# A change to a kernel

A Trainium2 kernel in raw Bass. Each change is traced through the code before it is run; then its result is given, and at the end why.

## The inputs

From the reference program:

~~~python
kernel_name = 'mk_conv_attn_hybrid_d4_conv_nchw512_r4_017889'
~~~

The reference program's inputs, by name, type and shape:

~~~text
x: float32 [8, 128, 16, 16]
L0_conv_Wq: float32 [16, 128]
L0_conv_bq: float32 [16]
L0_conv_Wk: float32 [16, 128]
L0_conv_bk: float32 [16]
L0_conv_Wv: float32 [128, 128]
L0_conv_bv: float32 [128]
L0_conv_gamma: float32 [1]
L0_conv_Wf: float32 [128, 128]
L0_conv_bn_w: float32 [128]
L0_conv_bn_b: float32 [128]
L0_conv_bn_mean: float32 [128]
L0_conv_bn_var: float32 [128]
L1_conv_Wq: float32 [64, 128]
L1_conv_bq: float32 [64]
L1_conv_Wk: float32 [64, 128]
L1_conv_bk: float32 [64]
L1_conv_Wv: float32 [128, 128]
L1_conv_bv: float32 [128]
L1_conv_Ws: float32 [16, 128]
L1_conv_bs: float32 [16]
L1_conv_We: float32 [16, 128]
L1_conv_be: float32 [16]
L2_attn_Wq: float32 [128, 128]
L2_attn_bq: float32 [128]
L2_attn_Wk: float32 [128, 128]
L2_attn_bk: float32 [128]
L2_attn_Wv: float32 [128, 128]
L2_attn_bv: float32 [128]
L2_attn_Wo: float32 [128, 128]
L2_attn_bo: float32 [128]
L2_ffn_gate_w: float32 [128, 8]
L2_ffn_gate_b: float32 [8]
L2_ffn_w1: float32 [8, 128, 512]
L2_ffn_b1: float32 [8, 512]
L2_ffn_w2: float32 [8, 512, 128]
L2_ffn_b2: float32 [8, 128]
L3_attn_Wq: float32 [128, 128]
L3_attn_Wkv: float32 [128, 256]
L3_attn_Wo: float32 [128, 128]
L3_attn_bo: float32 [128]
L3_ffn_router_w: float32 [128, 8]
L3_ffn_w1: float32 [8, 128, 256]
L3_ffn_w2: float32 [8, 256, 128]
L3_ffn_w3: float32 [8, 128, 256]
~~~

## The kernel

This version passes the check below. Parts that the changes do not touch are left out, as marked.

~~~python
from contextlib import ExitStack
import numpy as np
import concourse.bass as bass
from concourse import mybir
F32 = mybir.dt.float32
F32R = mybir.dt.float32r
BF16 = mybir.dt.bfloat16
ALU = mybir.AluOpType
ACT = mybir.ActivationFunctionType
AX = mybir.AxisListType
P = 128
B = 8
N = 256
S = N // P
T = B * N
# ... lines 16 to 22 left out
CH = 512
NCH = T // CH
BLK = B * P
# ... lines 26 to 31 left out
PACK = [
    ("Wqk0", 3 * KD), ("Wv0", P), ("Wf0", P), ("W1", 2 * QK1 + P + KD), ("We1", KD), ("ident", P),
    ("bv0", 1), ("bn_w", 1), ("bn_b", 1), ("bn_mean", 1), ("bn_var", 1), ("bq0", 1), ("bk0", 1), ("be1", 1),
    ("gamma", 1), ("bv2", 1), ("bias1", 2 * QK1 + P + KD),
# ... lines 36 to 46 left out
class Chain:
    def __init__(self, engine, sem):
        self.engine, self.sem, self.base, self.n, self.total = engine, sem, None, 0, 0
    def done(self, ins):
        ins.then_inc(self.sem, 1)
        self.n += 1
        return ins
    def wait(self):
        if self.base is None:
            self.engine.wait_ge(self.sem, self.total + self.n)
        else:
            self.engine.wait_ge(self.sem, self.base + self.n)
# ... lines 59 to 65 left out
def build(nc, a, out):
    ctx = ExitStack()
    with ctx:
        def sb(name, shape, dt=F32):
            return ctx.enter_context(nc.sbuf_tensor(name, shape, dt))
        def sem(name):
            return ctx.enter_context(nc.semaphore(name))
        ps = ctx.enter_context(nc.psum_tensor("ps", [P, 8, CH], F32))
# ... lines 74 to 76 left out
        def wc(name, lo=0, hi=None, rows=P):
            x, y = AT[name]
            return w[0:rows, x + lo:(y if hi is None else x + hi)]
        ident = wc("ident")
# ... lines 81 to 101 left out
        s_w, s_w2, s_id = sem("packed_loaded"), sem("rest_loaded"), sem("identb_ready")
        s_set_pe, s_set_v, s_set_p = sem("setup_pe"), sem("setup_dve"), sem("setup_pool")
        s_rot = sem("rotated_ready")
        dve_s, pool_s = sem("dve_steps"), sem("pool_steps")
        L = B // 2
        xs = own("xs", [P, L, CH])
# ... lines 108 to 110 left out
        q0 = own("q0", [KD, L, CH])
        k0 = own("k0", [KD, L, CH])
# ... lines 113 to 117 left out
        x1 = own("x1", [P, L, CH])
        pr1 = own("pr1", [P, L, 4, 272])
        ke1 = own("ke1", [KD, L, CH])
# ... lines 121 to 127 left out
        x2 = own("x2", [P, L, CH])
        names = ("xs0 xs1 xs2 xs3 qkp qk0 vtp vt0 ep nm ex an atp at0a at0v fp x1 prp pr kep ke z ez vd e1p nm1 ex1 a1 "
                 "a1p aT1 vp x2 tp tdone").split()
        m = {n: sem("l01_" + n) for n in names}
        block = room.enter_context(nc.Block())
        chv, chp = Chain(None, dve_s), Chain(None, pool_s)
        def ln_moments(dve, ch, halves, images=range(B)):
            for s in halves:
                for b in images:
                    k = dve.bn_stats(stats[:, s, b, :], t[:, s, b, :])
            ch.done(k)
            ch.wait()
            for s in halves:
                for b in images:
                    k = dve.bn_aggr(mv[:, s, b, :], stats[:, s, b, :])
            ch.done(k)
        KB2, QB2, VB2, OTB2, FB2, LB2 = 0, 4, (2, 4), 6, (2, 0), 4
# ... lines 145 to 169 left out
        def _(pool):
# ... lines 171 to 175 left out
            chp.done(pool.tensor_scalar(bn_s[:], wc("bn_var"), BN_EPS, None, ALU.add))
            chp.wait()
            chp.done(pool.tensor_tensor(bn_inv[:], bn_s[:], halfs[:, 0:1], ALU.pow))
            chp.wait()
            pool.tensor_tensor(bn_s[:], wc("bn_w"), bn_inv[:], ALU.mult).then_inc(s_set_p, 1)
            pool.wait_ge(s_w2, 16)
            pool.wait_ge(m["an"], L)
            for dst, plain, swapped in ((wb2, "Wqkv2", "Wqk2r"), (bb2, "bqk2", "bqk2r")):
                for i, (c_, s_) in enumerate((("cosq", "sinq"), ("cosk", "sink"))):
                    def heads(name):
                        return wc(name, i * P, (i + 1) * P).rearrange("p (h d) -> p h d", h=H)[:, None].to_broadcast([P, B, H, DH])
                    def angle(name):
                        return wc(name).rearrange("p (b d) -> p b d", b=B)[:, :, None].to_broadcast([P, B, H, DH])
# ... lines 189 to 194 left out
                    chp.wait()
                    chp.done(pool.tensor_tensor(o, o, turned, ALU.add))
                    chp.wait()
            pool.sem_inc(s_rot, 1)
        @block.tensor
        def _(pe):
            pe.wait_ge(s_w, 16)
            pe.matmul(ps[:, 0, 0:P], wc("Wv0"), wc("Wf0"), start=True, stop=True)
            pe.matmul(ps[:, 0, P:P + 1], wc("Wf0"), wc("bv0"), start=True, stop=True).then_inc(s_set_pe, 1)
            pe.wait_ge(s_set_v, 2)
            def keep_busy(bank, n):
                for _ in range(n):
                    pe.matmul(bank, ident, w[:, 0:CH], start=True, stop=True)
            def projections(p):
                pe.wait_ge(m[f"xs{p}"], 16)
                pe.matmul(bank(p, 0)[0:3 * KD], wc("Wqk0"), xs[:, p, :], start=True, stop=True).then_inc(m["qkp"], 1)
# ... lines 211 to 213 left out
            def energies(p):
# ... lines 215 to 220 left out
                x.then_inc(m["ep"], 1)
            def transposes(p):
                if p == 0:
                    pe.wait_ge(m["ex"], 4)
                    keep_busy(bank(0, 0), 2)
# ... lines 226 to 232 left out
            def fused(p):
                pe.wait_ge(m["at0a"], p + 1)
                pe.wait_ge(m["at0v"], p + 1)
                for b in range(2):
                    o = bank(p, 0)[:, b * N:(b + 1) * N]
                    pe.matmul(o, wc("Wf0"), xs[:, p, b * N:(b + 1) * N], start=True, stop=False)
# ... lines 239 to 241 left out
            def projections1(half):
                def step(p):
# ... lines 244 to 246 left out
                    for c in range(2):
                        at = (2 * half + c) * P
                        x = pe.matmul(bank(p, c)[:, 0:272], x1[:, p, at:at + P], wc("W1"), start=True, stop=True)
                    x.then_inc(m["prp"], 1)
                return step
            def keys1(p):
                pe.wait_ge(m["pr"], L + p + 1)
                pe.matmul(bank(p, 0)[0:KD], wc("We1"), x1[:, p, :], start=True, stop=True).then_inc(m["kep"], 1)
# ... lines 255 to 279 left out
            pe.wait_ge(s_rot, 1)
# ... lines 281 to 283 left out
        def _(act):
            act.wait_ge(s_set_v, 3)
            act.preload_act_table(ACT.Exp)
            def queries_keys(p):
                act.wait_ge(m["qkp"], p + 1)
                act.activation(q0[:, p, :], bank(p, 0)[0:KD], ACT.Identity, bias=wc("bq0", rows=KD)).then_inc(m["qk0"], 1)
                act.activation(k0[:, p, :], bank(p, 0)[2 * KD:3 * KD], ACT.Identity, bias=wc("bk0", rows=3 * KD)[2 * KD:]).then_inc(m["qk0"], 1)
            def exponentials(p):
                act.wait_ge(m["nm"], p + 1)
                for c in range(4):
                    act.activation(A0[:, p, c, :], bank(p, c // 2)[:, (c % 2) * N:(c % 2 + 1) * N], ACT.Exp,
                                   bias=nm0[:, p, c:c + 1], accum_out=sm0[:, p, c:c + 1]).then_inc(m["ex"], 1)
            def copy(p):
                act.wait_ge(m["atp"], 2 * p + 1)
                act.activation(AT0[:, p, 0:2, :], bank(p, 0).rearrange("p (a b) -> p a b", a=2), ACT.Copy).then_inc(m["at0a"], 1)
            def norm_relu(p):
                act.wait_ge(m["fp"], p + 1)
                act.activation(x1[:, p, :], bank(p, 0), ACT.Relu, bias=bn_t[:], scale=bn_s[:]).then_inc(m["x1"], 1)
            def keys1(p):
                act.wait_ge(m["kep"], p + 1)
                act.activation(ke1[:, p, :], bank(p, 0)[0:KD], ACT.Identity, bias=wc("be1", rows=KD)).then_inc(m["ke"], 1)
# ... lines 305 to 307 left out
            def exponentials1(p):
                act.wait_ge(m["nm1"], p + 1)
                for b in range(2):
                    act.activation(a1[:, p, b, :], bank(p, 1)[:, b * KD:(b + 1) * KD], ACT.Exp, bias=nm1[:, p, b:b + 1],
                                   accum_out=sm1[:, p, b:b + 1]).then_inc(m["ex1"], 1)
            def tokens(p):
                act.wait_ge(m["tp"], p + 1)
                act.activation(t[:, :, 2 * p:2 * p + 2, :].rearrange("p s b c -> p b s c"),
                               bank(p, 1).rearrange("p (b s c) -> p b s c", b=2, s=2), ACT.Copy).then_inc(m["tdone"], 1)
# ... lines 317 to 320 left out
        def _(dve):
# ... lines 322 to 325 left out
            dve.tensor_scalar(gM[:], ps[:, 0, 0:P], wc("gamma"), None, ALU.mult).then_inc(s_set_v, 1)
            dve.tensor_scalar(bn_t[:], ps[:, 0, P:P + 1], wc("gamma"), wc("bn_mean"), ALU.mult, ALU.subtract).then_inc(s_set_v, 1)
            dve.wait_ge(s_set_p, 1)
            dve.wait_ge(s_set_v, 2)
            dve.tensor_scalar(bn_t[:], bn_t[:], bn_s[:], wc("bn_b"), ALU.mult, ALU.add).then_inc(s_set_v, 1)
# ... lines 331 to 333 left out
            def maxima(p):
                dve.wait_ge(m["ep"], p + 1)
                dve.tensor_reduce(nm0[:, p, :], banks(p).rearrange("p a (i n) -> p (a i) n", i=2), AX.X, ALU.max,
                                  negate=True).then_inc(m["nm"], 1)
            def normalise(p):
                dve.wait_ge(m["ex"], 4 * p + 4)
                chv.done(dve.reciprocal(sm0[:, p, :], sm0[:, p, :]))
                chv.wait()
# ... lines 342 to 345 left out
            def projected1(half):
                def step(p):
                    dve.wait_ge(m["prp"], L * half + p + 1)
                    dve.tensor_tensor(pr1[:, p, 2 * half:2 * half + 2], banks(p)[:, :, 0:272],
                                      wc("bias1")[:, None].to_broadcast([P, 2, 272]), ALU.add).then_inc(m["pr"], 1)
                return step
            def gate_sums(p):
                dve.wait_ge(m["pr"], L + p + 1)
                chv.done(dve.tensor_tensor(qk1[:, p], pr1[:, p, :, 0:QK1], pr1[:, p, :, QK1:2 * QK1], ALU.mult))
                chv.wait()
                dve.tensor_reduce(g1[:, p, :], qk1[:, p], AX.X, ALU.add).then_inc(m["z"], 1)
            def gate(p):
                dve.wait_ge(m["ez"], p + 1)
                chv.done(dve.tensor_scalar(g1[:, p, :], g1[:, p, :], 1.0, None, ALU.add))
                chv.wait()
                chv.done(dve.reciprocal(g1[:, p, :], g1[:, p, :]))
                chv.wait()
# ... lines 363 to 367 left out
            def normalise1(p):
                dve.wait_ge(m["ex1"], 2 * p + 2)
                chv.done(dve.reciprocal(sm1[:, p, :], sm1[:, p, :]))
                chv.wait()
# ... lines 372 to 375 left out
            def attended1(p):
                dve.wait_ge(m["vp"], p + 1)
                dve.tensor_tensor(x2[:, p, :], x1[:, p, :], bank(p, 0), ALU.add).then_inc(m["x2"], 1)
            def moments(p):
                dve.wait_ge(m["tdone"], p + 1)
                ln_moments(dve, chv, range(S), (2 * p, 2 * p + 1))
# ... lines 382 to 385 left out
        lnT = sb("lnT", [P, S, BLK])
        xH = sb("xH", [P, T], F32R)
        xL = sb("xL", [P, T], F32R)
# ... lines 389 to 395 left out
        oT2 = own("oT2", [P, S, BLK])
        ln = {n: sem("ln_" + n) for n in "var rst nrm".split()}
        def ln_variance(dve, ch, s):
            ch.wait()
            dve.tensor_scalar(var[:, s, :], mv[:, s, :, 1], LN_EPS, None, ALU.add).then_inc(ln["var"], 1)
        def ln_pool(pool, n, s):
            pool.wait_ge(ln["var"], S * n + s + 1)
            pool.tensor_tensor(rstd[:, s, :], var[:, s, :], halfs[:], ALU.pow).then_inc(ln["rst"], 1)
        def ln_apply(dve, n, s):
            dve.wait_ge(ln["rst"], S * n + s + 1)
            for b in range(B):
                k = dve.tensor_scalar(xc[:, s, b, :], t[:, s, b, :], mv[:, s, b, 0:1], rstd[:, s, b:b + 1], ALU.subtract, ALU.mult)
            k.then_inc(ln["nrm"], 1)
        def add_bias(pool, n, name, done):
            for s in range(S):
                pool.wait_ge(ln["nrm"], S * n + s + 1)
                ts = t[:, s]
                pool.tensor_tensor(ts, ts, wc(name)[:, None].to_broadcast([P, B, P]), ALU.add).then_inc(done, 1)
        def keep_busy(pe, bank, n):
            for _ in range(n):
                pe.matmul(ps[:, bank, :], ident, w[:, 0:CH], start=True, stop=True)
        def flat(banks):
            return banks.rearrange("p a b -> p (a b)")
        def ln_transposes(pe, n, done, s, bank=0, each=B):
            pe.wait_ge(ln["nrm"], S * n + s + 1)
            for b in range(B):
# ... lines 422 to 427 stand in the diff
            return ps[:, bank:bank + 2, :].rearrange("p a (i n) -> p (a i) n", i=4)
        POOLS = (1, 3, 4, 6, 7)
        WPOOLS = ((1, 4, 6), (1, 3, 5, 7))
        def weighted(engine, s, q, v, out):
            return engine.tensor_tensor(out.rearrange("p k (h d) -> p k h d", h=H), v.rearrange("p k (h d) -> p k h d", h=H),
                                        sc2[:, s, q][:, :, :, None].to_broadcast([P, B, H, DH]), ALU.mult)
        def multiplied(engine, s, q, k, out):
            return engine.tensor_tensor(out, k, qkv[:, s, q, 0:P][:, None].to_broadcast([P, B, P]), ALU.mult)
        def weighted_there(engine, s, q):
            if q in WPOOLS[s]:
                engine.wait_ge(m2["wp"], s * len(WPOOLS[0]) + WPOOLS[s].index(q) + 1)
            else:
                engine.wait_ge(m2["wd"], s * (B - len(WPOOLS[0])) + len([x for x in range(q) if x not in WPOOLS[s]]) + 1)
        @block2.gpsimd
        def _(pool):
            for s in range(S):
                ln_pool(pool, 0, s)
# ... lines 445 to 452 left out
            def weights(s):
                pool.wait_ge(m2["vc"], s + 1)
                pool.wait_ge(m2["pn"], s + 1)
                for q in WPOOLS[s]:
                    if s:
                        pool.wait_ge(m2["pred"], q + 1)
# ... lines 459 to 463 left out
            ln_pool(pool, 1, 0)
        @block2.scalar
        def _(act):
            act.preload_act_table(ACT.Exp)
            def normalised(s, g):
                act.wait_ge(m2["ltp"], 2 * s + g + 1)
                act.activation(lnT[:, s, g * CH:(g + 1) * CH], ps[:, LB2 + 2 * s + g, :], ACT.Copy).then_inc(m2["lt"], 1)
            def keys(s):
                for g in range(2):
                    act.wait_ge(m2["kp"], 2 * s + g + 1)
                    act.activation(qkv[:, s, 4 * g:4 * g + 4, P:2 * P], ps[:, KB2 + g, :].rearrange("p (i n) -> p i n", i=4), ACT.Copy).then_inc(m2["kc"], 1)
            def values(s):
                act.wait_ge(m2["vp"], s + 1)
                act.activation(qkv[:, s, :, 2 * P:3 * P], eight(VB2[s]), ACT.Copy).then_inc(m2["vc"], 1)
            def exponentials(s):
# ... lines 479 to 486 stand in the diff
            normalised(1, 0)
            normalised(1, 1)
            values(0)
            exponentials(0)
            keys(1)
            values(1)
# ... lines 493 to 498 stand in the diff
                return lnT[:, s, i * P:(i + 1) * P]
            def queries(s):
                for i in range(B):
                    x = pe.matmul(ps[:, QB2 + i // 4, (i % 4) * P:(i % 4 + 1) * P], column(s, i), wb2[:, i, 0:P], start=True, stop=True)
                x.then_inc(m2["qp"], 1)
            def keys(s):
                for g in range(2):
                    for b in range(4):
                        i = 4 * g + b
                        x = pe.matmul(ps[:, KB2 + g, b * P:(b + 1) * P], column(s, i), wb2[:, i, P:2 * P], start=False, stop=b == 3)
                    x.then_inc(m2["kp"], 1)
            def values(s):
                for i in range(B):
                    x = pe.matmul(ps[:, VB2[s] + i // 4, (i % 4) * P:(i % 4 + 1) * P], column(s, i), wc("Wqkv2", 2 * P, 3 * P), start=True, stop=True)
                x.then_inc(m2["vp"], 1)
            def final_bias(s):
                for g in range(2):
# ... lines 516 to 530 stand in the diff
                    for k in range(B):
                        x = pe.matmul(o, pw[:, q, k, :], ident, start=k == 0, stop=k == B - 1)
                    x.then_inc(m2["pred"], 1)
            keep_busy(pe, OTB2, 2)
            ln_transposes(pe, 0, m2["ltp"], 0, LB2, 4)
            pe.wait_ge(m2["lt"], 2)
            queries(0)
            keys(0)
            ln_transposes(pe, 0, m2["ltp"], 1, LB2, 4)
            values(0)
            pe.wait_ge(m2["lt"], 4)
            pe.wait_ge(m2["q"], 1)
            queries(1)
            pe.wait_ge(m2["kc"], 2)
            pe.wait_ge(m2["red"], max(x for x in range(B) if x not in POOLS) + 1)
            keys_bias(pe, 1)
            keys(1)
            pe.wait_ge(m2["q"], 2)
            values(1)
            sums(0)
            final_bias(0)
            final(0)
# ... lines 553 to 562 stand in the diff
            def projected(s):
                dve.wait_ge(m2["qp"], s + 1)
                dve.tensor_tensor(qkv[:, s, :, 0:P], eight(QB2), bb2[:, :, 0:P], ALU.add).then_inc(m2["q"], 1)
            def products(s):
                dve.wait_ge(m2["q"], s + 1)
                dve.wait_ge(m2["kc"], 2 * (s + 1))
                own_before = None
                for q in range(B):
                    if q in POOLS:
                        n = len(POOLS) * s + POOLS.index(q)
                        dve.wait_ge(m2["pp"], n + 1)
                        over_width(s, q, prp[:, n % 2]).then_inc(m2["red"], 1)
                    else:
                        if own_before is not None:
                            dve.wait_ge(m2["red"], own_before)
                        chv.done(multiplied(dve, s, q, eight(KB2), prd[:]))
                        chv.wait()
                        over_width(s, q, prd[:]).then_inc(m2["red"], 1)
                        own_before = B * s + q + 1
            def weights(s):
                dve.wait_ge(m2["vc"], s + 1)
                for q in range(B):
                    if q not in WPOOLS[s]:
                        if s:
                            dve.wait_ge(m2["pred"], q + 1)
                        weighted(dve, s, q, eight(VB2[s]), pw[:, q]).then_inc(m2["wd"], 1)
            def over_width(s, q, src):
                return dve.tensor_reduce(sc2[:, s, q], src.rearrange("p k (h d) -> p k h d", h=H), AX.X, ALU.add)
            def centre(s):
                dve.wait_ge(m2["red"], B * (s + 1))
                sc = sc2[:, s]
                chv.done(dve.tensor_reduce(mx2[:, s], sc.rearrange("p q k h -> p q h k"), AX.X, ALU.max))
                chv.wait()
                dve.tensor_tensor(sc, sc, mx2[:, s][:, :, None].to_broadcast([P, B, B, H]), ALU.subtract).then_inc(m2["ep"], 1)
            def normalise(s):
                dve.wait_ge(m2["e"], s + 1)
                chv.done(dve.tensor_reduce(mx2[:, s], sc2[:, s].rearrange("p q k h -> p q h k"), AX.X, ALU.add))
                chv.wait()
                chv.done(dve.reciprocal(mx2[:, s], mx2[:, s]))
                chv.wait()
# ... lines 603 to 611 stand in the diff
                ln_apply(dve, 0, s)
            projected(0)
            products(0)
            centre(0)
            projected(1)
            normalise(0)
            weights(0)
            products(1)
            centre(1)
            normalise(1)
            weights(1)
            add(0)
            dve.wait_ge(m2["done"], 1)
# ... lines 625 to 632 stand in the diff
        def pair(x, c):
            return x[:, :, 2 * c:2 * c + 2]
        def pair_variance(dve, ch, c, cs=c3):
            ch.wait()
            dve.tensor_scalar(pair(var, c), pair(mv, c)[:, :, :, 1], LN_EPS, None, ALU.add).then_inc(cs["var"], 1)
        def pair_pool(pool, c, cs=c3):
            pool.wait_ge(cs["var"], c + 1)
            pool.tensor_tensor(pair(rstd, c), pair(var, c), halfs[:, 0:4].rearrange("p (s b) -> p s b", s=S), ALU.pow).then_inc(cs["rst"], 1)
        def pair_apply(dve, c, cs=c3):
            dve.wait_ge(cs["rst"], c + 1)
            for s in range(S):
                for b in (2 * c, 2 * c + 1):
                    k = dve.tensor_scalar(xc[:, s, b, :], t[:, s, b, :], mv[:, s, b, 0:1], rstd[:, s, b:b + 1], ALU.subtract, ALU.mult)
# ... lines 646 to 653 left out
        def pair_high(act, c, cs=c3):
            act.wait_ge(cs["tp"], c + 1)
            act.activation(xH[:, c * CH:(c + 1) * CH], pair_bank(c, cs), ACT.Copy).then_inc(cs["xh"], 1)
        def pair_low(dve, c, cs=c3):
            dve.wait_ge(cs["xh"], c + 1)
            cols = slice(c * CH, (c + 1) * CH)
            dve.tensor_tensor(xL[:, cols], pair_bank(c, cs), xH[:, cols].bitcast(F32), ALU.subtract).then_inc(cs["xl"], 1)
        def pair_columns(c):
            return lnT[:].rearrange("p s n -> p (s n)")[:, c * CH:(c + 1) * CH]
# ... lines 663 to 666 left out
        def tokens_out(act, c, bank):
            act.wait_ge(c4["rtp"], c + 1)
            act.activation(acc[:, c * CH:(c + 1) * CH], ps[:, bank, :], ACT.Copy).then_inc(c4["acc"], 1)
# ... lines 670 to 674 left out
        def gate_feature_major(xT, s):
            return xT[:].rearrange("p (b s n) -> p b s n", b=B, s=S)[:, :, s, :]
        def experts(layer, w_in, n_up, hid, gate_w, gate_b):
# ... lines 678 to 686 left out
            gT = own(f"gT_{layer}", [P, P])
# ... lines 688 to 690 left out
            bias = own(f"bias_{layer}", [P, 2, hc + 1])
            G = own(f"G_{layer}", [P, 2, T])
            hraw = own(f"hraw_{layer}", [P, 2, hc, CH])
            hH = own(f"hH_{layer}", [P, 2, hc, CH], F32R)
            hL = own(f"hL_{layer}", [P, 2, hc, CH], F32R)
            yg = own(f"yg_{layer}", [P, 2, CH])
# ... lines 697 to 704 left out
            z = {n: sem(f"ex{layer}_" + n) for n in "split wH hp act hm hH hl yp yg acc".split()}
            zw = [[sem(f"ex{layer}_{n}{p}") for n in ("w", "ga", "gb")] for p in range(2)]
            fin = {n: sem(f"fin{layer}_" + n) for n in "tp done st".split()}
            nn = 1 + layer
            blk = room.enter_context(nc.Block())
            @blk.sync
            def _(sp):
                def weights(j, p):
                    sp.wait_ge(z["split"], 2 * j + p + 1)
# ... lines 714 to 722 left out
                sp.wait_ge(gs["gT"], layer + 1)
                for s in range(S):
                    sp.dma_start(gd[layer].rearrange("e (b s n) -> s b e n", b=B, s=S)[s], gT[s * B * E:(s + 1) * B * E, :]).then_inc(gs["st"], 16)
                sp.wait_ge(gs["st"], 16 * S * (layer + 1))
                gates(0, 0)
                gates(0, 1)
                with sp.Fori(1, E // 2) as j:
                    for p in range(2):
                        weights(j, p)
                        gates(j, p)
                if layer == 1:
                    for c in range(NCH):
                        sp.wait_ge(z["acc"], summed(c))
                        sp.dma_start(out.rearrange("b c n -> c b n")[:, 2 * c:2 * c + 2, :],
                                     acc[:, c * CH:(c + 1) * CH].rearrange("c (b n) -> c b n", b=2)).then_inc(fin["st"], 16)
                    sp.wait_ge(fin["st"], 16 * NCH)
            @blk.gpsimd
# ... lines 740 to 750 stand in the diff
                    pool.wait_ge(z["wH"], 2 * j + p + 1)
                    pool.tensor_tensor(wL[:, p, 0:wcols], wraw[:, p, 0:wcols], wH[:, p, 0:wcols].bitcast(F32), ALU.subtract).then_inc(z["split"], 1)
                lower(0, 0)
                if layer == 0:
                    for i, (name, wh, wl) in enumerate((("Wq3", wq3H, wq3L), ("Wk3", wk3H, wk3L), ("Wv3", wv3H, wv3L))):
                        pool.wait_ge(w3["h"], i + 1)
                        pool.tensor_tensor(wl[:], wc(name), wh[:].bitcast(F32), ALU.subtract).then_inc(w3["l"], 1)
                    pool.wait_ge(w3["h"], 4)
                    pool.tensor_tensor(wtmp[:], wc("Wo3"), wo3[:, 0], ALU.subtract).then_inc(w3["r"], 1)
                    pool.wait_ge(w3["r"], 1)
                    pool.wait_ge(w3["h"], 5)
                    pool.tensor_tensor(wo3[:, 2], wtmp[:], wo3[:, 1], ALU.subtract).then_inc(w3["o"], 1)
                    chp.done(pool.tensor_copy(bo3p[:, 0], wc("bo3", rows=3)))
                    chp.wait()
                    chp.done(pool.tensor_tensor(bo3r[:], wc("bo3", rows=3), bo3p[:, 0], ALU.subtract))
                    chp.wait()
                    chp.done(pool.tensor_copy(bo3p[:, 1], bo3r[:]))
                    chp.wait()
                    chp.done(pool.tensor_tensor(bo3p[:, 2], bo3r[:], bo3p[:, 1], ALU.subtract))
                    chp.wait()
                    for i in range(3):
                        chp.done(pool.tensor_scalar(bo3p[:, i], bo3p[:, i], wc("ident", i, i + 1, rows=3), None, ALU.mult))
                    chp.wait()
                    chp.done(pool.tensor_tensor(bo3s[:], bo3p[:, 0], bo3p[:, 1], ALU.add))
                    chp.wait()
                    chp.done(pool.tensor_tensor(bo3s[:], bo3s[:], bo3p[:, 2], ALU.add))
                    chp.wait()
                with pool.Fori(0, E // 2 - 1) as j:
                    lower(j, 1)
                    lower(j + 1, 0)
                lower(E // 2 - 1, 1)
                if layer == 0:
                    pair_pool(pool, 0)
                    pair_pool(pool, 1)
            @blk.scalar
            def _(act):
                if layer == 0:
                    act.preload_act_table(ACT.Exp)
# ... lines 789 to 797 stand in the diff
                            tokens_out(act, 3, 7)
                        act.wait_ge(c4["tp"], c + 1)
                        act.activation(pair_columns(c), pair_bank(c, c4), ACT.Copy).then_inc(c4["lt"], 1)
                        pair_high(act, c, c4)
                act.wait_ge(gs["ep"], layer + 1)
                act.activation(pg[:], lg[:], ACT.Exp).then_inc(gs["e"], 1)
                if layer == 0:
                    act.wait_ge(w3["r"], 1)
                    act.activation(wo3[:, 1], wtmp[:], ACT.Copy).then_inc(w3["h"], 1)
                act.preload_act_table(ACT.Gelu if layer == 0 else ACT.Silu)
                for j, k, last in rounds(act):
                    item = 2 * NCH * j + k
                    act.wait_ge(z["hl"], 2 * (item - 1) + FREE_H)
                    def high(g):
# ... lines 812 to 814 left out
                        act.activation(hH[:, k % 2, 2 * g:2 * g + 2, :], hraw[:, k % 2, 2 * g:2 * g + 2, :], ACT.Copy).then_inc(z["hH"], 1)
                    for h in range(hc):
                        act.wait_ge(z["hp"], item * hc + h + 1)
                        if layer == 0:
                            act.activation(hraw[:, k % 2, h, :], ps[:, h, :], ACT.Gelu,
                                           bias=bias[:, place(k, last)[0], h:h + 1]).then_inc(z["act"], 1)
# ... lines 821 to 824 left out
                    if layer == 1:
                        act.wait_ge(z["yp"], item - 1 + FREE_Y)
                        for h in range(hc):
                            act.wait_ge(z["hm"], item * hc + h + 1)
                            act.activation(hH[:, k % 2, h, :], hraw[:, k % 2, h, :], ACT.Copy).then_inc(z["hH"], 1)
                    if isinstance(j, int) and item == 0:
                        act.wait_ge(gs["gp"], layer + 1)
                        act.activation(gT[:], ps[:, 7, 0:P], ACT.Copy).then_inc(gs["gT"], 1)
                if layer == 0:
                    pair_high(act, 0)
                    pair_high(act, 1)
            @blk.tensor
            def _(pe):
                LGB = 6
                def logits(r, columns):
# ... lines 840 to 852 stand in the diff
                    tokens_transposed(pe, 3, 7)
                    keep_busy(pe, 4, 1)
                    pair_transposes(pe, 2, c4)
                    pair_transposes(pe, 3, c4)
                    for c in range(NCH):
                        pe.wait_ge(c4["lt"], c + 1)
                        for i in range(4):
                            x = logits(i % 2 * B + 2 * c + i // 2, pair_columns(c)[:, i * P:(i + 1) * P])
                x.then_inc(gs["lgp"], 1)
                def gates_transposed():
                    pe.wait_ge(gs["g"], layer + 1)
                    if layer == 1:
                        pe.wait_ge(c4["acc"], NCH)
                    pe.transpose(ps[:, 7, 0:P], lg[:].rearrange("p r e -> p (r e)"), ident).then_inc(gs["gp"], 1)
                if layer == 0:
                    pe.wait_ge(gs["xl"], S)
                else:
                    pe.wait_ge(c4["xl"], NCH)
                pe.sem_inc(z["yp"], FREE_Y)
                def up(j, k, last):
                    j, k = (j, k) if k < 2 * NCH else (j + 1, 0)
                    item, (p, c) = 2 * NCH * j + k, place(k, last)
                    xa, xb = xH[:, c * CH:(c + 1) * CH], xL[:, c * CH:(c + 1) * CH]
                    if c == 0:
                        pe.wait_ge(z["split"], 2 * j + p + 1 + FREE_W)
# ... lines 878 to 898 left out
                def sums_transposed(c):
                    pe.wait_ge(z["acc"], summed(c))
                    for i in range(4):
                        x = pe.transpose(ps[:, 6 + c % 2, i * P:(i + 1) * P], acc[:, c * CH + i * P:c * CH + (i + 1) * P], ident)
# ... lines 903 to 915 left out
                    pair_transposes(pe, 1)
            @blk.vector
            def _(dve):
                chv.engine = dve
                half = hc // 2
                def upper(j, p):
                    dve.wait_ge(zw[p][0], 16 * (j + 1))
                    if not isinstance(j, int) or j > 0:
                        dve.wait_ge(z["yp"], NCH * (2 * j + p - 1) + FREE_Y)
                        dve.wait_ge(z["yg"], NCH * (2 * j + p - 1) + FREE_Y)
                    if layer == 0:
                        dve.tensor_copy(bias[:, p, :], wraw[:, p, wcols:])
                    dve.tensor_copy(wH[:, p, 0:wcols], wraw[:, p, 0:wcols]).then_inc(z["wH"], 1)
# ... lines 929 to 937 stand in the diff
                    pair_variance(dve, chv, 3, c4)
                    for c in range(1, NCH):
                        pair_apply(dve, c, c4)
# ... lines 941 to 952 stand in the diff
                    chv.done(dve.tensor_copy(lg[:], lgb))
                else:
                    chv.done(dve.tensor_tensor(lg[:], lgb, wc(gate_b)[:, None].to_broadcast([P, R, E]), ALU.add))
                chv.wait()
                chv.done(dve.tensor_reduce(gmx[:], lg[:], AX.X, ALU.max))
                chv.wait()
                dve.tensor_tensor(lg[:], lg[:], gmx[:, :, None].to_broadcast([P, R, E]), ALU.subtract).then_inc(gs["ep"], 1)
                dve.wait_ge(gs["e"], layer + 1)
                chv.done(dve.tensor_reduce(gmx[:], pg[:], AX.X, ALU.add))
                chv.wait()
                chv.done(dve.reciprocal(gmx[:], gmx[:]))
# ... lines 964 to 969 stand in the diff
                    if i > 0:
                        k = dve.tensor_tensor(cmp[:, :, i, 0:i], pg[:, :, 0:i], expert_i(i), ALU.is_ge)
                    if i + 1 < E:
                        k = dve.tensor_tensor(cmp[:, :, i, i + 1:E], pg[:, :, i + 1:E], expert_i(E - 1 - i), ALU.is_gt)
                chv.done(k)
                def multiplied_up(j, k):
                    item = 2 * NCH * j + k
                    for h in range(hc):
                        dve.wait_ge(z["act"], item * hc + h + 1)
                        dve.tensor_tensor(hraw[:, k % 2, h, :], hraw[:, k % 2, h, :], ps[:, 2 * h + 1, :], ALU.mult).then_inc(z["hm"], 1)
                if layer == 1:
                    multiplied_up(0, 0)
                chv.wait()
                chv.done(dve.tensor_reduce(lg[:], cmp[:], AX.X, ALU.add))
                chv.wait()
                k = dve.scalar_tensor_tensor(lg[:], lg[:], TOPK - 0.5, pg[:], ALU.is_lt, ALU.mult)
                if layer == 0:
                    k.then_inc(gs["g"], 1)
                else:
                    chv.done(k)
                    chv.wait()
                    chv.done(dve.tensor_reduce(gmx[:], lg[:], AX.X, ALU.add))
                    chv.wait()
                    chv.done(dve.reciprocal(gmx[:], gmx[:]))
                    chv.wait()
                    dve.tensor_tensor(lg[:], lg[:], gmx[:, :, None].to_broadcast([P, R, E]), ALU.mult).then_inc(gs["g"], 1)
                def add_sums(c):
                    dve.wait_ge(fin["tp"], c + 1)
                    tc = t[:, :, 2 * c:2 * c + 2, :].rearrange("p s b c -> p b s c")
                    dve.tensor_tensor(tc, tc, ps[:, 6 + c % 2, :].rearrange("p (b s c) -> p b s c", b=2, s=2), ALU.add).then_inc(fin["done"], 1)
                def moments_of_sums(c):
                    dve.wait_ge(fin["done"], c + 1)
                    ln_moments(dve, chv, range(S), (2 * c, 2 * c + 1))
                def gated(j, k, last):
# ... lines 1004 to 1008 left out
                    gsl = G[:, p, c * CH:(c + 1) * CH]
                    if layer == 0:
                        dve.scalar_tensor_tensor(yg[:, k % 2, :], ps[:, 4 + k % 2, :], bias[:, p, hc:hc + 1],
                                                 gsl, ALU.add, ALU.mult).then_inc(z["yg"], 1)
                    else:
                        dve.tensor_tensor(yg[:, k % 2, :], ps[:, 4 + k % 2, :], gsl, ALU.mult).then_inc(z["yg"], 1)
                def added(j, k, last):
                    item, c = 2 * NCH * j + k, place(k, last)[1]
                    ac = acc[:, c * CH:(c + 1) * CH]
                    dve.wait_ge(z["yg"], item + 1 + FREE_Y)
                    dve.tensor_tensor(ac, ac, yg[:, k % 2, :], ALU.add).then_inc(z["acc"], 1)
# ... lines 1020 to 1024 left out
                dve.wait_ge(s_rot if layer == 0 else c4["acc"], 2 if layer == 0 else NCH)
                for j, k, last in rounds(dve):
# ... lines 1027 to 1032 left out
                    for g in range(2):
                        src, hi = hraw[:, k % 2, g * half:(g + 1) * half, :], hH[:, k % 2, g * half:(g + 1) * half, :]
                        dve.wait_ge(z["hH"], 2 * item + g + 1)
                        dve.tensor_tensor(hL[:, k % 2, g * half:(g + 1) * half, :], src, hi.bitcast(F32), ALU.subtract).then_inc(z["hl"], 1)
# ... lines 1037 to 1073 left out
        m3 = {n: sem("at3_" + n) for n in
              "sm sa vp vf v0 vr v prj pru prl sp sb sub ex p tp pt op o otp ot fp done".split()}
# ... lines 1076 to 1099 left out
        def _(pool):
            pair_pool(pool, 2)
            pair_pool(pool, 3)
            def split_values(b):
# ... lines 1104 to 1110 left out
                pool.tensor_tensor(r, v, vp3[:, b, :, :, 0, :], ALU.subtract).then_inc(m3["vr"], 1)
# ... lines 1112 to 1114 left out
                pool.tensor_tensor(vp3[:, b, :, :, 2, :], r, vp3[:, b, :, :, 1, :], ALU.subtract).then_inc(m3["v"], 1)
# ... lines 1116 to 1122 left out
        def _(act):
            act.preload_act_table(ACT.Exp)
            def upper(b, g, part, bank=QKB):
                act.wait_ge(m3["prj"], 4 * b + 2 * g + part + 1)
                dst, scale = ((q3H, DH ** -0.5), (k3H, 1.0))[part]
                act.activation(dst[:, g, :], ps[:, bank, part * N:(part + 1) * N], ACT.Copy, scale=scale).then_inc(m3["pru"], 1)
            def rounded(b, g):
# ... lines 1130 to 1133 left out
                act.activation(s3[:, g % 2], ps[:, SB + 2 * (g % 2):SB + 2 * (g % 2) + 2, :].rearrange("p a (s n) -> p (a s) n", s=2), ACT.Copy).then_inc(m3["sb"], 1)
# ... lines 1135 to 1142 left out
            def evacuate(b, g):
# ... lines 1144 to 1147 left out
                act.activation(pT3[:, g % 2].rearrange("p h k n -> p (h k n)"), psb(TB), ACT.Copy).then_inc(m3["pt"], 1)
            for n in range(4):
                upper(*fragment(0, 0, n), bank=n)
            def values_out(c, n):
                act.wait_ge(m3["vp"], c + n)
                act.activation(v3f[:, 2 * c:2 * (c + n)].rearrange("p b s c -> p (b s c)"), flat(ps[:, 4 + c:4 + c + n, :]), ACT.Copy).then_inc(m3["vf"], 1)
# ... lines 1154 to 1177 left out
        def _(pe):
            pe.wait_ge(w3["l"], 3)
            pe.wait_ge(w3["o"], 1)
            pe.wait_ge(c3["xl"], 2)
            def project(b, g, part, bank=QKB):
# ... lines 1183 to 1185 left out
                xa, xb = xH[:, bass.ds(b * N, N)], xL[:, bass.ds(b * N, N)]
# ... lines 1187 to 1236 left out
            def final(b):
                pe.wait_ge(m3["ot"], b + 1)
# ... lines 1239 to 1246 left out
            def project_values(c):
                if c >= 2:
                    pe.wait_ge(c3["xl"], c + 1)
                for i in range(4):
                    o, cols = ps[:, 4 + c, i * P:(i + 1) * P], slice(c * CH + i * P, c * CH + (i + 1) * P)
                    pe.matmul(o, xH[:, cols], wv3H[:], start=True, stop=False)
                    pe.matmul(o, xL[:, cols], wv3H[:], start=False, stop=False)
                    x = pe.matmul(o, xH[:, cols], wv3L[:], start=False, stop=True)
                x.then_inc(m3["vp"], 1)
            def sums_transposed(c):
                for i in range(4):
                    x = pe.transpose(ps[:, 6 + c % 2, i * P:(i + 1) * P], acc[:, c * CH + i * P:c * CH + (i + 1) * P], ident)
# ... lines 1259 to 1300 left out
        def _(dve):
            chv.engine = dve
            def lower(b, g, part, bank=QKB):
                dve.wait_ge(m3["pru"], 4 * b + 2 * g + part + 1)
                src = ps[:, bank, part * N:(part + 1) * N]
                if part == 0:
                    x = dve.scalar_tensor_tensor(q3L[:, g, :], src, DH ** -0.5, q3H[:, g, :].bitcast(F32), ALU.mult, ALU.subtract)
                else:
                    x = dve.scalar_tensor_tensor(k3S[:, g, :], k3H[:, g, :].bitcast(F32), wc("kmask"), src, ALU.mult, ALU.add)
                x.then_inc(m3["prl"], 1)
            def centre(b, g):
                dve.wait_ge(m3["sb"], 4 * b + g + 1)
                chv.done(dve.tensor_tensor(mxh3[:], s3[:, g % 2, :, 0:P], s3[:, g % 2, :, P:N], ALU.max))
                chv.wait()
                chv.done(dve.tensor_reduce(mx3[:, g, :], mxh3[:], AX.X, ALU.max))
                chv.wait()
                for r in range(4):
                    dve.tensor_scalar(s3[:, g % 2, r, :], s3[:, g % 2, r, :], mx3[:, g, r:r + 1], None, ALU.subtract).then_inc(m3["sub"], 1)
            def normalise(b, g):
                dve.wait_ge(m3["ex"], 4 * (4 * b + g) + 4)
                chv.done(dve.reciprocal(sm3[:, g, :], smb3[:, g, :]))
                chv.wait()
# ... lines 1323 to 1329 left out
            def gather(b, half):
# ... lines 1331 to 1333 left out
                with nc.allow_low_precision(reason="the reference's output here is bfloat16; the sum itself is float32"):
                    dve.tensor_reduce(by_head(o3b[:])[:, :, 4 * half:4 * half + 4, :],
                                      ps[:, OB, 0:384].rearrange("p (s h a d) -> p s h d a", s=S, h=4, a=3),
                                      AX.X, ALU.add).then_inc(m3["o"], 1)
            def copy_out(b):
# ... lines 1339 to 1341 left out
                dve.tensor_copy(oT3[:], psb(FB)[:, 0:N]).then_inc(m3["ot"], 1)
            def add(b):
                dve.wait_ge(m3["fp"], b + 1)
                tb = t[:, :, bass.ds(b, 1), :].rearrange("p s b c -> p s (b c)")
                dve.tensor_tensor(tb, tb, ps[:, FB, 0:N].rearrange("p (s c) -> p s c", s=S), ALU.add).then_inc(m3["done"], 1)
            def add_sums(c):
                dve.wait_ge(m3["sm"], c - 1)
                tc = t[:, :, 2 * c:2 * c + 2, :].rearrange("p s b c -> p b s c")
                dve.tensor_tensor(tc, tc, ps[:, 6 + c % 2, :].rearrange("p (b s c) -> p b s c", b=2, s=2), ALU.add).then_inc(m3["sa"], 1)
            def finished(c):
                dve.wait_ge(m3["done"], 2 * c + 2)
                ln_moments(dve, chv, range(S), (2 * c, 2 * c + 1))
# ... lines 1354 to 1356 left out
            for c in (2, 3):
                add_sums(c)
                dve.wait_ge(m3["sa"], c - 1)
                ln_moments(dve, chv, range(S), (2 * c, 2 * c + 1))
# ... lines 1361 to 1366 left out
            def step(b, g, first):
# ... lines 1368 to 1384 left out
                if g == 3 and not first:
                    add(b - 1)
# ... lines 1387 to 1397 left out
            add(B - 1)
        experts(1, a["ex3"], 2, F3, "router3", None)
        room.close()
def _layout(inp):
# ... lines 1402 to 1410 left out
        return np.repeat(x.reshape(P, H, 1, DH), 2, axis=2).reshape(P, 2 * H * DH)
# ... lines 1412 to 1416 left out
    parts = {
# ... lines 1418 to 1426 left out
        "gamma": rows(inp["L0_conv_gamma"]), "bv2": col(inp["L2_attn_bv"]),
# ... lines 1428 to 1450 left out
~~~

## The check

Each version is built for the chip and then run in the instruction-level simulator with its race detector on. The run must end, and the outputs must be finite and agree with the reference within bounds. A version can fail by a data race, a semaphore race, a deadlock, NaN or inf, wrong values, a read of memory that it has not written, or a refusal by the build. The simulator fills memory that was never written with NaN and refuses most reads of bytes that still belong to an earlier tile. The race detector takes semaphore waits and drains, with what follows from them, as order. Queue order serves between TensorE's matmuls and transposes, except in the row-tile case below; on another engine it does not order a compute instruction's write after an earlier compute instruction's read, whatever the distance. It also counts as data races, when nothing orders them, two engines on one PSUM bank and 32-partition quadrant, reads included; two matmuls from different row tiles of one tiling mode into one bank and quadrant; and two Pool instructions in which different Q7 cores both read or both write the same 16 partitions, the cores being counted from each operand's start partition. A wait on an engine's compute instruction covers its earlier compute instructions. Most reads of SBUF or PSUM bytes last written under another tensor's name are refused, padding included.

## Change 1, to the kernel above

~~~diff
--- before.py
+++ after.py
@@ -422,6 +422,7 @@
                 x = pe.transpose(ps[:, bank + 2 * s + b // 4, (b % 4) * P:(b % 4 + 1) * P], xc[:, s, b, :], ident)
                 if b % each == each - 1:
                     x.then_inc(done, 1)
+        gs = {n: sem("gate_" + n) for n in "ltp lt xl lgp ep e g gp gT st".split()}
         m2 = {n: sem("at2_" + n) for n in "ltp lt qp kp vp q kc vc ep e pn pp red wp wd pred ot op done".split()}
         block2 = room.enter_context(nc.Block())
         def eight(bank):
@@ -479,8 +480,9 @@
                 act.wait_ge(m2["ep"], s + 1)
                 act.activation(sc2[:, s], sc2[:, s], ACT.Exp).then_inc(m2["e"], 1)
             def sums(s):
-                act.wait_ge(m2["pred"], B * (s + 1))
-                act.activation(oT2[:, s, :], flat(ps[:, OTB2:OTB2 + 2, :]), ACT.Identity, bias=wc("bv2")).then_inc(m2["ot"], 1)
+                for g in range(2):
+                    act.wait_ge(m2["pred"], B * s + 4 * (g + 1))
+                    act.activation(oT2[:, s, g * CH:(g + 1) * CH], ps[:, OTB2 + g, :], ACT.Identity, bias=wc("bv2")).then_inc(m2["ot"], 1)
             normalised(0, 0)
             normalised(0, 1)
             keys(0)
@@ -493,6 +495,8 @@
             sums(0)
             exponentials(1)
             sums(1)
+            act.wait_ge(gs["ltp"], 1)
+            act.activation(lnT[:, 0, :], flat(ps[:, 2:4, :]), ACT.Copy).then_inc(gs["lt"], 1)
         @block2.tensor
         def _(pe):
             def column(s, i):
@@ -516,15 +520,15 @@
                     pe.matmul(ps[:, FB2[s] + g, :].rearrange("p (i n) -> p i n", i=4), ones[:],
                               wc("bo2", rows=1)[:, None].to_broadcast([1, 4, P]), start=True, stop=False)
             def final(s):
-                pe.wait_ge(m2["ot"], s + 1)
                 for g in range(2):
+                    pe.wait_ge(m2["ot"], 2 * s + g + 1)
                     for b in range(4):
                         x = pe.matmul(ps[:, FB2[s] + g, b * P:(b + 1) * P], oT2[:, s, (4 * g + b) * P:(4 * g + b + 1) * P], wc("Wo2"),
                                       start=False, stop=b == 3)
-                x.then_inc(m2["op"], 1)
+                    x.then_inc(m2["op"], 1)
             def sums(s):
                 if s:
-                    pe.wait_ge(m2["ot"], s)
+                    pe.wait_ge(m2["ot"], 2 * s)
                 for q in range(B):
                     weighted_there(pe, s, q)
                     o = ps[:, OTB2 + q // 4, (q % 4) * P:(q % 4 + 1) * P]
@@ -553,10 +557,11 @@
             pe.wait_ge(m2["red"], B + max(x for x in range(B) if x not in POOLS) + 1)
             pe.wait_ge(m2["kc"], 4)
             final_bias(1)
-            pe.wait_ge(m2["ot"], 1)
+            pe.wait_ge(m2["ot"], 2)
             keep_busy(pe, OTB2, 3)
             sums(1)
             final(1)
+            ln_transposes(pe, 1, gs["ltp"], 0, 2)
         @block2.vector
         def _(dve):
             chv.engine = dve
@@ -603,9 +608,13 @@
                 dve.tensor_tensor(sc2[:, s], sc2[:, s], mx2[:, s][:, :, None].to_broadcast([P, B, B, H]), ALU.mult).then_inc(m2["pn"], 1)
                 dve.wait_ge(m2["pn"], s + 1)
             def add(s):
-                dve.wait_ge(m2["op"], s + 1)
+                dve.wait_ge(m2["op"], 2 * (s + 1))
                 ts = t[:, s]
                 dve.tensor_tensor(ts, ts, ps[:, FB2[s]:FB2[s] + 2, :].rearrange("p a (b c) -> p (a b) c", c=P), ALU.add).then_inc(m2["done"], 1)
+            def add_half(s, g):
+                dve.wait_ge(m2["op"], 2 * s + g + 1)
+                ts = t[:, s, 4 * g:4 * g + 4]
+                dve.tensor_tensor(ts, ts, ps[:, FB2[s] + g, :].rearrange("p (b c) -> p b c", c=P), ALU.add).then_inc(m2["done"], 1)
             for s in range(S):
                 ln_variance(dve, chv, s)
             for s in range(S):
@@ -625,8 +634,11 @@
             ln_moments(dve, chv, [0])
             ln_variance(dve, chv, 0)
             ln_apply(dve, 1, 0)
-            add(1)
-        gs = {n: sem("gate_" + n) for n in "ltp lt xl lgp ep e g gp gT st".split()}
+            for g in range(2):
+                add_half(1, g)
+                dve.wait_ge(m2["done"], g + 2)
+                ln_moments(dve, chv, [1], range(4 * g, 4 * g + 4))
+            ln_variance(dve, chv, 1)
         w3 = {n: sem("w3_" + n) for n in "h l r o".split()}
         c3 = {n: sem("chunk3_" + n) for n in "var rst nrm tp xh xl".split()}
         c4 = {n: sem("chunk4_" + n) for n in "var rst nrm tp xh xl lt rtp acc".split()}
@@ -740,11 +752,11 @@
             def _(pool):
                 pool.sem_inc(z["split"], FREE_W)
                 chp.engine = pool
+                if layer == 0:
+                    ln_pool(pool, nn, 1)
                 chp.done(pool.memset(cmp[:], 0.0))
                 if layer == 0:
                     pool.memset(acc[:], 0.0).then_inc(s_rot, 1)
-                if layer == 0:
-                    ln_pool(pool, nn, 1)
                 else:
                     pair_pool(pool, 3, c4)
                 def lower(j, p):
@@ -789,9 +801,8 @@
                     for name, wh in (("Wq3", wq3H[:]), ("Wk3", wk3H[:]), ("Wv3", wv3H[:]), ("Wo3", wo3[:, 0])):
                         act.activation(wh, wc(name), ACT.Copy).then_inc(w3["h"], 1)
                 if layer == 0:
-                    for s in range(S):
-                        act.wait_ge(gs["ltp"], s + 1)
-                        act.activation(lnT[:, s, :], flat(ps[:, 2 * s:2 * s + 2, :]), ACT.Copy).then_inc(gs["lt"], 1)
+                    act.wait_ge(gs["ltp"], 2)
+                    act.activation(lnT[:, 1, :], flat(ps[:, 2:4, :]), ACT.Copy).then_inc(gs["lt"], 1)
                 else:
                     for c in range(NCH):
                         if c == 2:
@@ -840,13 +851,14 @@
                     return pe.matmul(ps[:, LGB, r * E:(r + 1) * E], columns, wc(gate_w), start=True, stop=True)
                 if layer == 0:
                     for s in range(S):
-                        ln_transposes(pe, nn, gs["ltp"], s)
+                        pe.wait_ge(gs["lt"], s + 1)
+                        if s == 1:
+                            keep_busy(pe, 5, 1)
+                        for b in range(B):
+                            x = logits(s * B + b, lnT[:, s, b * P:(b + 1) * P])
                         if s == 0:
                             keep_busy(pe, 5, 2)
-                        pe.wait_ge(gs["lt"], s + 1)
-                        for b in range(B):
-                            x = logits(s * B + b, lnT[:, s, b * P:(b + 1) * P])
-                        keep_busy(pe, 5, 1 + s)
+                            ln_transposes(pe, nn, gs["ltp"], 1)
                 else:
                     pair_transposes(pe, 0, c4)
                     pair_transposes(pe, 1, c4)
@@ -929,9 +941,15 @@
                 dve.sem_inc(z["hl"], FREE_H)
                 dve.sem_inc(z["yg"], FREE_Y)
                 dve.sem_inc(z["acc"], FREE_ACC)
-                if layer == 0:
-                    ln_moments(dve, chv, [1])
-                    ln_variance(dve, chv, 1)
+                def split(s, low):
+                    dve.wait_ge(gs["lt"], s + 1)
+                    lnv = lnT[:, s, :].rearrange("p (b n) -> p b n", b=B)
+                    chv.done(dve.tensor_copy(gate_feature_major(xH, s), lnv))
+                    chv.wait()
+                    dve.tensor_tensor(gate_feature_major(xL, s), low.rearrange("p (b n) -> p b n", b=B), gate_feature_major(xH, s).bitcast(F32),
+                                      ALU.subtract).then_inc(gs["xl"], 1)
+                if layer == 0:
+                    split(0, lnT[:, 0, :])
                     ln_apply(dve, nn, 1)
                 else:
                     ln_moments(dve, chv, range(S), (6, 7))
@@ -941,12 +959,8 @@
                 upper(0, 0)
                 for c in range(NCH if layer == 1 else 0):
                     pair_low(dve, c, c4)
-                for s in range(S if layer == 0 else 0):
-                    dve.wait_ge(gs["lt"], s + 1)
-                    lnv = lnT[:, s, :].rearrange("p (b n) -> p b n", b=B)
-                    chv.done(dve.tensor_copy(gate_feature_major(xH, s), lnv))
-                    chv.wait()
-                    dve.tensor_tensor(gate_feature_major(xL, s), lnv, gate_feature_major(xH, s).bitcast(F32), ALU.subtract).then_inc(gs["xl"], 1)
+                if layer == 0:
+                    split(1, flat(ps[:, 2:4, :]))
                 dve.wait_ge(gs["lgp"], layer + 1)
                 lgb = ps[:, 6, 0:R * E].rearrange("p (r e) -> p r e", r=R)
                 if gate_b is None:
@@ -964,6 +978,8 @@
                 chv.wait()
                 chv.done(dve.tensor_tensor(pg[:], pg[:], gmx[:, :, None].to_broadcast([P, R, E]), ALU.mult))
                 chv.wait()
+                if layer == 0:
+                    dve.wait_ge(s_rot, 2)
                 for i in range(E):
                     def expert_i(n):
                         return pg[:, :, i:i + 1].to_broadcast([P, R, n])
~~~

### Trace

1. Hunks in order.
- `gs` semaphores are created before `m2`.
- ACT `sums(s)` is split by bank 6/7, with two `ot` increments per s.
- ACT block2 tail copies banks 2,3 into `lnT[:, 0]`.
- PE `final` waits and increments per g, and `sums(s)` waits `ot` 2s.
- The PE wait on `ot` goes from 1 to 2, and a block2 tail transposes `xc[:, 0]` into banks 2,3.
- DVE `add` waits `op` 2(s+1). `add_half` is new. Moments and variance of half 1 move into block2.
- Pool layer 0 runs `ln_pool` before the memsets of `cmp` and `acc`.
- ACT layer 0 copies half 1 only.
- PE layer 0 is reordered.
- DVE gains `split(0)` and `split(1)`, the latter reading PSUM, plus a wait `s_rot` 2 before writing `cmp`.

2. `ot` and `pred`. PE increments `pred` once per q: 1..8 for s=0, 9..16 for s=1. ACT waits 8s+4(g+1), which gives 4, 8, 12, 16. At `pred` 4, outputs q=0..3 are complete in bank 6 and PE goes on in `OTB2 + q // 4` = bank 7. Could ACT and PE meet in one bank? For s=0 they are on 6 and 7. For s=1, PE first waits `ot` 2, when both reads are done, and only then does `keep_busy(pe, OTB2, 3)` overwrite bank 6. `oT2[:, s, g*CH:(g+1)*CH]` covers 1024 = BLK columns in two halves, and `final` for g reads columns (4g+b)*P, inside half g. Its waits 2s+g+1 are 1, 2, 3, 4, matching the increments.

3. `op`. `final(0)` gives 1, 2 and `final(1)` gives 3, 4. `add(0)` waits 2. `add_half(1,0)` waits 3 and reads bank 0 while PE may still write bank 1. `add_half(1,1)` waits 4. Shapes: `t[:, 1, 4g:4g+4]` is [P,4,128], and one bank viewed as (b c) is [P,4,128]. It has one PSUM operand, which VectorE may take. `done` runs 1, 2, 3, and the waits are 1, then g+2 = 2 and 3.

4. Moments of half 1. Is `t` read after its write lands? `dve.wait_ge(m2["done"], g + 2)` stands between. `bn_stats` for images 0..3 write `stats[:, 1, b]`, then `ch.done` and `ch.wait` precede `bn_aggr`; images 4..7 use other addresses. `ln_variance` begins with `ch.wait()`, whose target is the last `bn_aggr`, so all eight `mv` entries are covered. Overwriting `mv[:, 1]` follows the reads of `ln_apply(dve, 0, 1)`, because many completed DVE waits lie between. `var` counts: 2 from n=0, 3 for half 0, 4 here. Pool waits S*1+1+1 = 4.

5. The tail transposes. `ln_transposes(pe, 1, gs["ltp"], 0, 2)` waits `nrm` 3 and writes banks 2 + b//4, so 2 and 3. Who read those last? `add(0)` read FB2[0] = 2,3. DVE waited `done` 1 before the moments and `ln_apply(dve, 1, 0)`, whose last instruction raises `nrm` to 3, so that read is behind the wait. Value reads of banks 2,3 by ACT and DVE come before `pred` 8 and before `final(0)`. `add_half` reads banks 0,1 only. With each = B the single increment falls at b=7, so `ltp` = 1.

6. ACT tail: after `ltp` 1 it overwrites `lnT[:, 0]`. PE `queries(0)`, `keys(0)` and `values(0)` read it earlier, and the wait on a later PE instruction covers them. Cycle check: this copy needs PE, PE needs `nrm` 3, DVE needs `rst` 3 from Pool's `ln_pool(pool, 1, 0)`, and that needs `var` 3. None of these wait on `lt`. PE reaches the tail after `final(1)`, which needs `ot` 4, and ACT issues `sums(1)` before waiting `ltp`. No cycle.

7. PE layer 0. s=0: wait `lt` 1, eight logits into bank 6, `keep_busy` on bank 5, then transposes of half 1 with default bank 0, so 0+2*1 = banks 2,3. Has ACT finished reading them for half 0? `lt` 1 is that very copy. Bank 6 was last read by ACT `sums(1)`, earlier on ACT than `lt` 1 and also behind `ot` 3. Bank 5 last held `VB2[1]` values, and their weighting was waited on by `weighted_there`. s=1: wait `lt` 2, `keep_busy` on 5, logits. `x` is then the last logit, so `lgp` covers all 16. ACT waits `ltp` 2 (PE, after `nrm` 4), reads banks 2,3 and writes `lnT[:, 1]`, whose PE readers are older.

8. DVE layer 0. `split(0, lnT[:, 0, :])` needs `lt` 1, already supplied in block2. The copy to `xH` is followed by `chv.wait()`, then `xL`. `ln_apply(dve, nn, 1)` waits `rst` 4, raised by Pool from `var` 4 without any memset first. `nrm` becomes 4, which feeds PE, then ACT `lt` 2, then `split(1)`. `upper(0, 0)` between them waits on the weight DMA, unchanged.

9. `split(1, flat(ps[:, 2:4, :]))`: does DVE meet ACT or PE in banks 2,3? ACT's read is behind `lt` 2. PE's next writes to banks 0..3 are the `up` matmuls, after `pe.wait_ge(gs["xl"], S)`, and the second `xl` increment is on the instruction that reads PSUM. PE between times touches only 5 and 6. The bytes were written in full by 8 transposes of 128 columns, and the values equal `lnT[:, 1]`. The operand view [P,8,128] matches `gate_feature_major`. The other input is in SBUF, so only one input is PSUM.

10. `cmp`. Earlier its memset stood before `ln_pool` on Pool, so `rst` ordered it; that is gone in layer 0. Does anything replace it? `dve.wait_ge(s_rot, 2)` comes before the first `cmp` write. `s_rot` has `sem_inc` to 1 in the first block and the `acc` memset to 2. The memset of `cmp` is the Pool instruction just before, and the wait covers it. In layer 1 `pair_pool(pool, 3, c4)` still follows the memset under the `else`, as before. DVE does not touch `cmp` or `acc` earlier in layer 0. Pool reaches the memsets once `var` is 4, so the new wait ends.

11. Block boundary: the printed lines do not show what it emits. The old text read `t[:, 1]` in the next block right after an unwaited `add(1)`, which fits a boundary that orders. The new code waits explicitly there. The new cross-block pairs carry `var` or `lt`. Moving `gs` changes creation order only, not the number of semaphores. Pool lines 445 to 452 are left out; they could hold a use of a recounted semaphore, but none is visible.

12. Weighing: the recounted semaphores `ot`, `op`, `done`, `ltp` and `lt` agree on both sides. The riskiest new access is DVE's read of banks 2,3 in `split(1)`, closed by the `lt` 2 wait before and by `gs["xl"]` after. Next is `cmp`, closed by `dve.wait_ge(s_rot, 2)`. No fault was found, so the forecast is that the version passes.

Verdict before the run: it passes the check (chance of passing: 91 in 100).

### Result

The version passed the check.

## Why change 1 passed

A near version failed with a data race:

~~~text
RaceCondition: Single-core race (core 0)
WRITE(cmp_0) without proper synchronization with prior op WRITE(cmp_0) which is Pool instruction #45, but this WRITE is only synchronized with Pool instructions through #44.
Prior Instruction I-1221 :  PL Memset out=[dt.float32@cmp_0_set:[[1024, 128], [1, 1024]]] mode=Const constant=0  update:S[pool_steps]++1
Current Instruction I-2753 : DVE TensorTensor wait:S[dve_steps]>=53 out=[dt.float32@cmp_0_set+1:[[1024, 128], [64, 16], [1, 7]]] in=[dt.float32@pg_0_set+1:[[128, 128], [8, 16], [1, 7]], dt.float32@pg_0_set:[[128, 128], [8, 16], [0, 7]]] op=AluOpType.is_gt 
~~~

From that version to this one:

~~~diff
--- before.py
+++ after.py
@@ -979,4 +979,6 @@
                 chv.done(dve.tensor_tensor(pg[:], pg[:], gmx[:, :, None].to_broadcast([P, R, E]), ALU.mult))
                 chv.wait()
+                if layer == 0:
+                    dve.wait_ge(s_rot, 2)
                 for i in range(E):
                     def expert_i(n):
~~~

The easiest place to break is Pool's `cmp` zeroing. Before the change, `pool.memset(cmp[:], 0.0)` stood ahead of `ln_pool(pool, nn, 1)`, so DVE's `rst` wait in `ln_apply(dve, nn, 1)` covered it too. The change puts `ln_pool` first in layer 0, so that `rst` increment no longer says anything about the later memset.

The added `dve.wait_ge(s_rot, 2)` restores the order. `s_rot` is 1 after the first block's `pool.sem_inc(s_rot, 1)` and reaches 2 only with `pool.memset(acc[:], 0.0).then_inc(s_rot, 1)`, issued right after the `cmp` memset. By the checker's stated rule, a wait on an engine's compute instruction covers its earlier compute instructions.

The near version lacks only that wait. Its message names the Memset I-1221, Pool instruction #45, and DVE's `is_gt` write I-2753, ordered only through #44. #44 is likely the `ln_pool` power. I-2753's own wait is on `dve_steps`, DVE's semaphore, which says nothing of Pool. The existing `s_rot` wait before the rounds comes after the `cmp` writes, too late for them.

On a chip. No chip run of this version is shown, and a pass in the simulator leaves that open.

The trace in hindsight. The forecast was right. Step 10 decided it: it saw that moving `ln_pool` removed the ordering through `rst`, and found `s_rot` 2 as the replacement, with `sem_inc` giving 1 and the `acc` memset 2. The near run confirms that this wait is needed. Recounting `ot`, `op`, `done`, `var`, `nrm` and `lt` gives the trace's values. Step 12 ranked the PSUM read of `split(1)` above `cmp`; the near run shows the fault at `cmp`, and none was run for the other. Step 11 rested partly on left-out Pool lines and on a guess about the block boundary; the pass settles for the checker that no failure arises there.

To carry over. When a signalled instruction is moved ahead of a write on the same engine whose own signal, if any, the other engines do not wait on (here the `cmp` memset raises only `pool_steps`), check which other-engine accesses relied on that signal to cover the write, and find a later signal that is waited on before the first of them.
